# A change to a kernel

A Trainium2 kernel in raw Bass. Each change is traced through the code before it is run; then its result is given, and at the end why.

## The inputs

From the reference program:

~~~python
kernel_name = 'mk_decoder_preln_d2_seqx_r8_31b36b'
~~~

The reference program's inputs, by name, type and shape:

~~~text
x: float32 [2, 512, 128]
ctx_2048: float32 [2, 77, 256]
mask_BxS2_ik0: int32 [2, 77]
mask_BxS2_if0: int32 [2, 77]
L0_attn_wq: float32 [128, 128]
L0_attn_wk: float32 [128, 128]
L0_attn_wv: float32 [128, 128]
L0_attn_wo: float32 [128, 128]
L0_attn_rf: float32 [32, 8]
L0_xattn_b: float32 [1]
L0_ffn_clip_x: float32 [1]
L0_ffn_clip_down: float32 [1]
L0_ffn_w_gate: float32 [352, 128]
L0_ffn_w_up: float32 [352, 128]
L0_ffn_w_down: float32 [128, 352]
L1_attn_Wq: float32 [128, 128]
L1_attn_Wk: float32 [128, 128]
L1_attn_Wv: float32 [128, 128]
L1_attn_ln_gamma: float32 [128]
L1_attn_ln_beta: float32 [128]
L1_xattn_W_in: float32 [128, 128]
L1_xattn_b_in: float32 [128]
L1_xattn_g_res: float32 [128]
L1_xattn_g_init: float32 [256]
L1_ffn_wg: float32 [128, 8]
L1_ffn_w1: float32 [8, 128, 256]
L1_ffn_w3: float32 [8, 128, 256]
L1_ffn_w2: float32 [8, 256, 128]
~~~

## The kernel

This version passes the check below. Parts that the changes do not touch are left out, as marked.

~~~python
import math
from contextlib import ExitStack
import numpy as np
import concourse.bass as bass
import concourse.mybir as mybir
ACT = mybir.ActivationFunctionType
ALU = mybir.AluOpType
AX = mybir.AxisListType
F32 = mybir.dt.float32
BF16 = mybir.dt.bfloat16
I32 = mybir.dt.int32
P = 128
B = 2
S = 512
D = 128
NT = B * S // P
TB = NT // B
H16, DH8 = 16, 8
M_RF = 32
FC = H16 * M_RF // P
HX, DX = 8, 16
SC = 77
CTX = 256
FF = 352
NFC = (FF + P - 1) // P
FFL = FF - (NFC - 1) * P
NE, HID, CAP = 8, 256, 512
EPS = 1e-5
MAGIC = 1.5 * 2.0 ** 23
QMAX = 127.0
TWO_PI = 6.2831850
DT = -math.log(-math.expm1(-0.001))
DECAY = math.exp(-DT)
BCOEF = math.exp(-0.001)
W9 = DH8 + 1
W17 = DX + 1
TERM_RUNS = ((0, 3, 0, 0, 0, 1), (3, 2, 1, 0, 0, 1), (5, 1, 2, 0, 0, 1))
NTERM = 6
KS = NTERM * DH8
HP = H16 // 2
NPAIR = B * HP
NPSTEP = 8
W18 = 2 * W9
POOL_STEPS = (0, 3, 6)
def shifted_before(i, by_pool):
    return sum(((n % NPSTEP) in POOL_STEPS) == by_pool for n in range(i))
SEL_J = 16
SEL_SHIFTS = (26, 22, 18, 14, 10, 6, 2, -2)
CONST = {}
_at = 0
for _name, _n in (("ident", P), ("halfpi", 1), ("eps", 1), ("eps2", 1), ("iota_p", 1), ("bd16", H16), ("bd8", HX), ("bd4", 4),
                  ("rowsel", P), ("group", P), ("lmat", SC), ("tri", SC), ("ones", P),
                  ("fold", W18), ("dist", 2 * S - P), ("iota_l", S)):
    CONST[_name] = (_at, _at + _n)
    _at += _n
NCONST = _at
def constants():
    c = np.zeros((P, NCONST), np.float32)
    p = np.arange(P)
    def put(name, a):
        lo, hi = CONST[name]
        c[:a.shape[0], lo:hi] = a
# ... lines 63 to 75 left out
    put("lmat", np.where(lag >= 0, DECAY ** np.maximum(lag, 0).astype(np.float64), 0.0))
    put("tri", lag >= 0)
    put("ones", np.ones((P, P)))
    put("dist", np.abs(p[:, None] - (np.arange(2 * S - P)[None] - (S - P))) / S * D ** -0.5)
    put("iota_l", np.tile(np.arange(S)[None], (P, 1)))
    return c
def build(nc, x_in, ctx_in, ctxkT_in, xmask_in, lens_in, wqkv0_in, wqk0_in, wo0_in, rf_in, bias0_in, clips_in,
          wgu_in, wd_in, wqkv1_in, gamma_in, beta_in, win_in, bin_in, gres_in, ginit_in,
          wg_in, w1_in, w3_in, w2_in, const_in, jbits_in, out, parts_dram, STOP=99):
    with ExitStack() as ctx:
        def sb(name, shape, dt=F32):
            return ctx.enter_context(nc.sbuf_tensor(name, shape, dt))
        def sem(name):
            return ctx.enter_context(nc.semaphore(name))
        psum = ctx.enter_context(nc.psum_tensor("psum", [P, 8, 512], F32))
        const = sb("const", [P, NCONST])
        def cst(name, rows=P):
            lo, hi = CONST[name]
            return const[0:rows, lo:hi]
# ... lines 95 to 97 left out
        tmp = sb("tmp", [P, NT, D])
        arena = sb("arena", [P, 5 * NT * P])
        stats = sb("stats", [P, NT, 6])
        mv = sb("mv", [P, NT, 2])
# ... lines 102 to 139 left out
        clipe = sb("clipe", [1, 2])
        clipf = sb("clipf", [1, 2])
        wgu = sb("wgu", [P, 2 * NFC * P + FF])
        wmax = sb("wmax", [P, 2 * NFC + 1])
        wscale = sb("wscale", [P, 2 * NFC + 1])
        winv = sb("winv", [P, 2 * NFC + 1])
        wq_bf = sb("wq_bf", [P, 2 * NFC * P + FF], BF16)
        wguT = sb("wguT", [P, 2 * NFC * P], BF16)
        wdT = sb("wdT", [P, NFC * P], BF16)
        wdrow = sb("wdrow", [1, P])
        wdscale = sb("wdscale", [P, P])
        amax = sb("amax", [P, 2])
        hmax = sb("hmax", [P, 2 * NFC])
        gmax = sb("gmax", [1, 2])
        gsc = sb("gsc", [1, 2, 2])
        act_sc = sb("act_sc", [P, 2, 2])
        iscale = sb("iscale", [P, 2 * NFC])
        xq = big[:, 4096:4608].bitcast(BF16)
        xqT = big[:, 4608:5120].bitcast(BF16)
        hf = arena[:, 0:NFC * NT * P].rearrange("p (c n) -> p c n", c=NFC)
        hq = arena[:, NFC * NT * P:].bitcast(BF16)[:, 0:NFC * NT * P].rearrange("p (c n) -> p c n", c=NFC)
        wqkv1 = sb("wqkv1", [P, 3 * D])
        heads = big[:, 0:8192].bitcast(BF16).rearrange("p (w h n) -> p w h n", w=2, h=HP)
        pT = big[:, 8192:16384].rearrange("p (s h k n) -> p s h k n", s=2, h=2, k=4)
        resid = arena[:, 0:2 * NT * P].rearrange("p (w n) -> p w n", w=2)
        part = arena[:, 2 * NT * P:].bitcast(BF16).rearrange("p (w k n) -> p w k n", w=2, k=3)
        vpad = sb("vpad", [P, NT, H16, 32])
        tw = ring
        oT1 = sg[:, 0:2, :]
        tmax = sb("tmax", [P, 8])
        gamma = sb("gamma", [P, D])
        beta = sb("beta", [P, D])
        win = sb("win", [P, D])
        bin_row = sg[0:1, 2, :]
        gres = sb("gres", [P, 1])
        ginit = sb("ginit", [SC, D])
        lens_i = sb("lens_i", [SC, B], I32)
        lens_f = sb("lens_f", [SC, B])
        bidx = sb("bidx", [SC, 2, B])
        bhit = arena[0:SC, 0:2 * S].rearrange("p (b n) -> p b n", b=B)
        bmask = arena[0:SC, 2 * S:3 * S]
        bcum = arena[0:SC, 3 * S:4 * S]
        onehot = sb("onehot", [SC, B, S])
        csum = sb("csum", [SC, B])
        csq = sg[0:SC, 3, 0:CTX]
        upd = sb("upd", [SC, B, D])
        depool = sb("depool", [SC, B, D])
        zeros = arena[0:SC, 4 * S:5 * S]
        wg = sb("wg", [P, NE])
        w1 = arena[:, 0:NE * HID].rearrange("p (e n) -> p e n", e=NE)
        w3 = arena[:, NE * HID:2 * NE * HID].rearrange("p (e n) -> p e n", e=NE)
        w2 = sb("w2", [P, NE, 2, D])
        smx = sb("smx", [P, NT])
        lg = sb("lg", [P, NT, NE])
        sc8 = sb("sc8", [P, NT, NE])
        sT = big[0:NE, 15 * NT * P:16 * NT * P]
        sbc = big[:, 0:NT * P]
        selw = big[:, NT * P:4 * NT * P].rearrange("p (k n) -> p k n", k=3)
        jbits = sb("jbits", [P, len(SEL_SHIFTS)], I32)
        thr = sb("thr", [P, 1], I32)
        cand = sb("cand", [P, 1], I32)
        cnt = sb("cnt", [P, 2])
        flag = sb("flag", [P, 1], BF16)
        digit = sb("digit", [P, 1], I32)
        need = sb("need", [P, 1])
        group_bf = sb("group_bf", [P, P], BF16)
        selmask = big[:, 4 * NT * P:5 * NT * P]
        smask = sb("smask", [P, NT, NE])
        ys = big[:, 5 * NT * P:7 * NT * P].rearrange("p (k t d) -> p k t d", k=2, t=NT)
        ysT = big[:, 7 * NT * P:9 * NT * P].rearrange("p (k n) -> p k n", k=2)
        hmoe = big[:, 9 * NT * P:15 * NT * P].rearrange("p (s k n) -> p s k n", s=3, k=2)
        in_x = [sem(f"in_x{b}") for b in range(B)]
        in_names = ["const_a", "const_b", "wqkv0", "wqk0", "wo0", "rf", "ctx", "ctxkT", "xmask", "bias0", "clips", "wgu",
                    "wqkv1", "gb", "win", "bin", "lens", "wg", "jbits"]
        loaded = {n: sem("in_" + n) for n in in_names}
        var_ready, std_ready, y_ready, yT_psum, yT_ready = (sem(n) for n in ("var_ready", "std_ready", "y_ready", "yT_psum", "yT_ready"))
        YT0 = (0, 2, None, 4, 6, 8)
        s = {n: sem(n) for n in (
            "dve_chain act_chain pool_chain identbf_ready rfbd_ready wf_psum wf_ready qkv_psum sq_ready v_ready nsq_ready fexp_ready vext_ready "
# ... lines 219 to 224 left out
            "scores_psum tw_ready shifted_pool shifted_dve oT1_ready o_psum t_psum p_ready pv_done wdb_used out1_ready lno_var lno_std x3_ready "
            "len_ready cs_psum hit_ready cnt_psum csq_ready cstd_ready upd_ready dep_psum dep_ready wing_ready onehot_ready e_psum "
            "x4_ready lg_psum lgm_ready lge_ready s_ready sT_psum sT_ready sbc_psum sbc_ready flag_ready digit_psum "
            "selmask_ready smaskT_psum smask_ready ys_ready ysT_psum ysT_ready ab_psum silu_ready h_ready "
# ... lines 229 to 231 left out
        bank = [psum[:, i, :] for i in range(8)]
        block = ctx.enter_context(nc.Block())
        @block.sync
        def _(sp):
# ... lines 236 to 241 left out
            sp.dma_start(wqk0[:, :, :], wqk0_in).then_inc(loaded["wqk0"], 16)
            sp.dma_start(const[:, n_a:], const_in[:, n_a:]).then_inc(loaded["const_b"], 16)
            sp.dma_start(wo0[:, :], wo0_in).then_inc(loaded["wo0"], 16)
            sp.dma_start(ctxkT[:, :, :], ctxkT_in).then_inc(loaded["ctxkT"], 16)
# ... lines 246 to 248 left out
            sp.dma_start(clips[:, :], clips_in).then_inc(loaded["clips"], 16)
            sp.dma_start(lens_i[:, :], lens_in).then_inc(loaded["lens"], 16)
            sp.dma_start(wgu[:, 0:2 * NFC * P].rearrange("p (c n) -> p c n", n=P),
                         wgu_in.rearrange("(c p) n -> p c n", p=P)).then_inc(loaded["wgu"], 16)
            sp.dma_start(wgu[:, 2 * NFC * P:], wd_in).then_inc(loaded["wgu"], 16)
            sp.dma_start(wqkv1[:, :], wqkv1_in).then_inc(loaded["wqkv1"], 16)
            def rows(v, n, r=P):
                return v.rearrange("(a n) -> a n", a=1).to_broadcast([r, n])
# ... lines 257 to 300 left out
        def _(pe):
            ident = cst("ident")
            def transpose_y(i):
                for b in range(B):
                    for t in range(TB * b, TB * b + TB):
                        pe.wait_ge(y_ready, NT * i + t + 1)
                        last = pe.transpose(bank[b][:, (t % TB) * P:(t % TB + 1) * P], y[:, t, :], ident)
                    last.then_inc(yT_psum, 1)
# ... lines 309 to 311 left out
            for w in range(2):
                pe.matmul(bank[4 + w], lhsT=wqk0[:, w, :], rhs=rf_bd[:, :, :], start=True, stop=True).then_inc(s["wf_psum"], 1)
            transpose_y(0)
            pe.wait_ge(loaded["wqkv0"], 16)
            for t in range(NT):
# ... lines 317 to 320 left out
                pe.matmul(bank[2 + t % 2][:, 0:3 * D], lhsT=yT[:, t * P:(t + 1) * P], rhs=wqkv0[:, :],
                          start=True, stop=True).then_inc(s["qkv_psum"], 1)
            pe.wait_ge(s["wf_ready"], 2)
            def project(u):
                if u >= 4:
                    pe.wait_ge(s["frac_ready"], u - 3)
                b, i = divmod(u, 2 * FC)
                if i < TB:
                    t = TB * b + i
                    l, r = yT[:, t * P:(t + 1) * P], wf[:, 1, :]
                else:
                    c = i - TB
                    l, r = wf[:, 0, c * P:(c + 1) * P], yT[:, b * S:(b + 1) * S]
                pe.matmul(bank[4 + u % 4], lhsT=l, rhs=r, start=True, stop=True).then_inc(s["proj_psum"], 1)
            def key_sums(b, c):
                pe.wait_ge(s["feat_ready"], 2 * (2 * FC * b + TB))
                for f in range(2):
                    for t in range(TB * b, TB * b + TB):
                        last = pe.matmul(bank[2 + b][:, (f * FC + c) * 36:(f * FC + c + 1) * 36],
                                         lhsT=kfeat[:, t, f, c * P:(c + 1) * P], rhs=vext0[:, t, 4 * c:4 * c + 4, :],
                                         start=(t == TB * b), stop=(t == TB * b + TB - 1))
                if c == FC - 1:
                    last.then_inc(s["kv_psum"], 1)
            def query_sums(b, c):
                pe.wait_ge(s["kv_ready"], b + 1)
                pe.wait_ge(s["feat_ready"], 2 * (2 * FC * b + TB + c + 1))
                if b:
                    pe.wait_ge(s["o_ready"], 1)
                for t in range(TB * b, TB * b + TB):
                    i = t % TB
                    for f in range(2):
                        last = pe.matmul(bank[i // 2][:, (i % 2) * H16 * W9 + c * 36:(i % 2) * H16 * W9 + (c + 1) * 36],
                                         lhsT=qfeat[:, c, f, t * P:(t + 1) * P],
                                         rhs=kv_bd[:, b, f * FC + c, :, :], start=(f == 0), stop=(f == 1))
                if c == FC - 1:
                    last.then_inc(s["qkvo_psum"], 1)
            def turn_o(b):
                pe.wait_ge(s["o_ready"], b + 1)
                for t in range(TB * b, TB * b + TB):
                    last = pe.transpose(bank[2 + b][:, (t % TB) * P:(t % TB + 1) * P], tmp[:, t, :], ident)
                last.then_inc(s["oT_psum"], 1)
            for u in range(4):
                project(u)
            pe.wait_ge(s["vext_ready"], 2)
            pe.wait_ge(yT_ready, YT0[0] + 2)
            for i in range(16):
                if i + 4 < 16:
                    project(i + 4)
                if 4 <= i < 8:
                    key_sums(0, i - 4)
                elif 8 <= i < 12:
                    query_sums(0, i - 8)
                elif i >= 12:
                    key_sums(1, i - 12)
            turn_o(0)
            pe.wait_ge(s["frac_ready"], 16)
            pe.wait_ge(loaded["const_b"], 16)
            for c in range(FC):
                query_sums(1, c)
                if c == 0:
                    pe.wait_ge(s["len_ready"], 1)
                    pe.matmul(bank[6][0:SC, 0:B], lhsT=cst("tri", SC), rhs=lens_f[:, :], start=True, stop=True).then_inc(s["cs_psum"], 1)
                elif c == 2:
                    for b in range(B):
                        pe.wait_ge(s["hit_ready"], b + 1)
                        pe.matmul(bank[6 + b][0:SC, :], lhsT=cst("ones", SC)[:, 0:SC], rhs=bhit[:, b, :],
                                  start=True, stop=True).then_inc(s["cnt_psum"], 1)
            pe.wait_ge(loaded["wo0"], 16)
            for b in range(B):
                if b:
                    turn_o(1)
                    pe.wait_ge(s["identbf_ready"], 1)
                    pe.wait_ge(s["wq_ready"], 1)
                    pe.wait_ge(s["onehot_ready"], 2)
                    wps = bank[6].bitcast(BF16)
                    for c in range(2 * NFC):
                        last = pe.transpose(wps[:, c * P:(c + 1) * P], wq_bf[:, c * P:(c + 1) * P], ident_bf[:, :])
                    last.then_inc(s["wT_psum"], 1)
                    wps = bank[7].bitcast(BF16)
                    for c in range(NFC):
                        n = P if c < NFC - 1 else FFL
                        at = 2 * NFC * P + c * P
                        last = pe.transpose(wps[0:n, c * P:(c + 1) * P], wq_bf[:, at:at + n], ident_bf[:, :])
                    last.then_inc(s["wT_psum"], 1)
                    pe.transpose(bank[2][0:1, 0:P], wscale[:, 2 * NFC:2 * NFC + 1], ident).then_inc(s["wdrow_psum"], 1)
                pe.wait_ge(s["oT_ready"], b + 1)
                for t in range(TB * b, TB * b + TB):
                    last = pe.matmul(bank[4 + b][:, (t % TB) * D:(t % TB + 1) * D], lhsT=oT[:, t * P:(t + 1) * P], rhs=wo0[:, :],
                                     start=True, stop=True)
                last.then_inc(s["wo_psum"], 1)
            pe.wait_ge(s["wdrow_ready"], 1)
            pe.matmul(bank[2][:, P:2 * P], lhsT=cst("ones", 1), rhs=wdrow[:, :], start=True, stop=True).then_inc(s["wdb_psum"], 1)
            if STOP >= 2:
                transpose_y(1)
                pe.wait_ge(s["kx_ready"], 1)
                pe.wait_ge(s["vx_ready"], 2)
                def x_scores(t):
                    if t % TB == 0:
                        pe.wait_ge(yT_ready, YT0[1] + t // TB + 1)
                    if t >= 2:
                        pe.wait_ge(s["sx_read"], t - 1)
                    for g in range(2):
                        last = pe.matmul(bank[2 + 2 * (t % 2) + g][:, 0:4 * SC], lhsT=yT[:, t * P:(t + 1) * P],
                                         rhs=kx_bd[:, t // TB, 4 * g:4 * g + 4, :], start=True, stop=True)
                    last.then_inc(s["sx_psum"], 1)
                def x_turn(t):
                    pe.wait_ge(s["px_ready"], t + 1)
                    if t >= 1:
                        pe.wait_ge(s["pxT_ready"], t)
                    for h in range(HX):
                        last = pe.transpose(bank[6 + h // 4][0:SC, (h % 4) * P:(h % 4 + 1) * P], lx[:, t % 3, h, :], ident)
                    last.then_inc(s["pxT_psum"], 1)
                def x_values(t):
                    pe.wait_ge(s["pxT_ready"], t + 1)
                    if t >= 2:
                        pe.wait_ge(s["ox_used"], t - 1)
                    for h in range(HX):
                        last = pe.matmul(bank[t % 2][:, h * W17:(h + 1) * W17], lhsT=pxT[:, t % 2, h * P:(h + 1) * P],
                                         rhs=vx[:, t // TB, h, :], start=True, stop=True)
                    last.then_inc(s["ox_psum"], 1)
                pe.wait_ge(s["wT_ready"], 2)
# ... lines 442 to 452 left out
            if STOP >= 3:
                pe.wait_ge(s["amax_ready"], 1)
                pe.transpose(bank[2][0:1, 0:P], amax[:, 0:1], ident).then_inc(s["amaxT_psum"], 1)
                pe.wait_ge(s["gsc_ready"], 1)
                pe.matmul(bank[3][:, 0:2], lhsT=cst("ones", 1), rhs=gsc[:, 0, :], start=True, stop=True).then_inc(s["gscb_psum"], 1)
                xps = [bank[b].bitcast(BF16) for b in range(B)]
                for b in range(B):
# ... lines 460 to 464 left out
                for u in range(2 * NFC):
# ... lines 466 to 469 left out
                    for w in range(2):
                        last = pe.matmul(bank[2 + 2 * (u % 3) + w], lhsT=wguT[:, (w * NFC + c) * P:(w * NFC + c + 1) * P],
                                         rhs=xqT[:, b * S:(b + 1) * S], start=True, stop=True)
                    last.then_inc(s["gu_psum"], 1)
                pe.wait_ge(s["hmax_ready"], 1)
                pe.transpose(bank[0][0:1, 0:P], amax[:, 1:2], ident).then_inc(s["hmaxT_psum"], 1)
                pe.wait_ge(s["gsh_ready"], 1)
                pe.matmul(bank[1][:, 0:2], lhsT=cst("ones", 1), rhs=gsc[:, 1, :], start=True, stop=True).then_inc(s["gshb_psum"], 1)
                for b in range(B):
                    pe.wait_ge(s["hq_ready"], b + 1)
# ... lines 480 to 485 left out
            if STOP >= 4:
                transpose_y(3)
                pe.wait_ge(loaded["wqkv1"], 16)
                for b in range(B):
                    pe.wait_ge(yT_ready, YT0[3] + b + 1)
                    for w in range(2):
                        pe.matmul(bank[2 + 2 * b + w], lhsT=wqkv1[:, w * D:(w + 1) * D], rhs=yT[:, b * S:(b + 1) * S],
                                  start=True, stop=True).then_inc(s["q1_psum"], 1)
                for b in range(B):
                    for t in range(TB * b, TB * b + TB):
                        last = pe.matmul(bank[6 + b][:, (t % TB) * D:(t % TB + 1) * D], lhsT=yT[:, t * P:(t + 1) * P],
                                         rhs=wqkv1[:, 2 * D:3 * D], start=True, stop=True)
                    last.then_inc(s["v1_psum"], 1)
                pe.wait_ge(s["vpad_ready"], 4)
                pe.wait_ge(s["upd_ready"], 1)
                pe.matmul(bank[6][0:SC, 0:B * D], lhsT=cst("lmat", SC), rhs=upd[:, :, :], start=True, stop=True).then_inc(s["dep_psum"], 1)
                pe.wait_ge(s["dep_ready"], 1)
                pe.wait_ge(s["heads_loaded"], 2 * 2 * NTERM * 16)
                def scores(i):
                    if i >= 4:
                        pe.wait_ge(s["tw_ready"], i - 2)
                    pair, q = i // NPSTEP, (i % NPSTEP) // 2
                    b, hp = divmod(pair, HP)
                    for a in range(2):
                        rows = slice(64 * a, 64 * a + KS)
                        pe.matmul(bank[(i + a) % 4], lhsT=heads[rows, 0, hp, b * S + q * P:b * S + (q + 1) * P],
                                  rhs=heads[rows, 1, hp, b * S:(b + 1) * S], start=True, stop=True).then_inc(s["scores_psum"], 1)
                def turn(i):
                    by_pool = i % NPSTEP in POOL_STEPS
                    pe.wait_ge(s["shifted_pool"] if by_pool else s["shifted_dve"], shifted_before(i, by_pool) + 1)
                    if i >= 2:
                        pe.wait_ge(s["p_ready"], i - 1)
                    for k in range(4):
                        last = pe.transpose(bank[4 + i % 2][:, k * P:(k + 1) * P], tw[:, i % 8, k * P:(k + 1) * P], ident)
                    last.then_inc(s["t_psum"], 1)
                def values(pair, a):
                    b, hp = divmod(pair, HP)
                    pe.wait_ge(s["p_ready"], NPSTEP * pair + NPSTEP - 1 + a)
                    if a == 0 and pair >= 2:
                        pe.wait_ge(s["out1_ready"], pair - 1)
                    for k in range(4):
                        last = pe.matmul(bank[6 + pair % 2][32 * k:32 * k + 32, :], lhsT=vpad[:, b * TB + k, 2 * hp + a, :],
                                         rhs=pT[:, pair % 2, a, k, :], start=(a == 0), stop=(a == 1), tile_position=(0, 32 * k))
                    last.then_inc(s["pv_done"], 1)
                def fold(pair):
                    pe.wait_ge(s["oT1_ready"], pair + 1)
                    for q in range(4):
                        last = pe.matmul(bank[6 + pair % 2][:, q * W18:(q + 1) * W18], lhsT=oT1[:, pair % 2, q * P:(q + 1) * P],
                                         rhs=cst("fold"), start=True, stop=True)
                    last.then_inc(s["o_psum"], 1)
                scores(0)
# ... lines 537 to 550 left out
            if STOP >= 5:
# ... lines 552 to 554 left out
                for b in range(B):
                    pe.matmul(bank[2 + b], lhsT=cst("ones", 1), rhs=bin_row, start=True, stop=False)
                    for t in range(TB * b, TB * b + TB):
                        pe.matmul(bank[2 + b][:, (t % TB) * D:(t % TB + 1) * D], lhsT=onehot[:, b, (t % TB) * P:(t % TB + 1) * P],
# ... lines 559 to 566 left out
            if STOP >= 6:
                transpose_y(5)
                pe.wait_ge(loaded["wg"], 16)
                for t in range(NT):
                    if t % TB == 0:
                        pe.wait_ge(yT_ready, YT0[5] + t // TB + 1)
                    last = pe.matmul(bank[2][:, t * NE:(t + 1) * NE], lhsT=yT[:, t * P:(t + 1) * P], rhs=wg[:, :],
                                     start=True, stop=True)
                last.then_inc(s["lg_psum"], 1)
                pe.wait_ge(s["s_ready"], 1)
# ... lines 577 to 580 left out
                for b in range(B):
                    pe.wait_ge(s["sT_ready"], b + 1)
                    pe.matmul(bank[5 + b], lhsT=cst("rowsel", NE), rhs=sT[:, b * S:(b + 1) * S], start=True, stop=True).then_inc(s["sbc_psum"], 1)
                def turn_ys(e):
                    pe.wait_ge(s["ys_ready"], e + 1)
                    for b in range(B):
                        if e >= 1:
                            pe.wait_ge(s["ysT_ready"], 2 * e - 1 + b)
                        for t in range(TB * b, TB * b + TB):
                            last = pe.transpose(bank[b][:, (t % TB) * P:(t % TB + 1) * P], ys[:, e % 2, t, :], ident)
                        last.then_inc(s["ysT_psum"], 1)
                def hidden(e, u):
                    c, b = divmod(u, 2)
                    g = 4 * e + u
                    pe.wait_ge(s["ysT_ready"], 2 * e + b + 1)
                    if g >= 2:
                        pe.wait_ge(s["h_ready"], g - 1)
                    for w, ww in enumerate((w1, w3)):
                        last = pe.matmul(bank[2 + 2 * (u % 2) + w], lhsT=ww[:, e, c * P:(c + 1) * P],
                                         rhs=ysT[:, e % 2, b * S:(b + 1) * S], start=True, stop=True)
                    last.then_inc(s["ab_psum"], 1)
                def down(e):
                    pe.wait_ge(s["h_ready"], 4 * e + 4)
                    if e >= 1:
                        pe.wait_ge(s["acc_done"], 2 * e)
                    for b in range(B):
                        for t in range(TB * b, TB * b + TB):
                            for c in range(2):
                                last = pe.matmul(bank[6 + b][:, (t % TB) * D:(t % TB + 1) * D], lhsT=hmoe[:, e % 3, c, t * P:(t + 1) * P],
                                                 rhs=w2[:, e, c, :], start=(c == 0), stop=(c == 1))
                        last.then_inc(s["w2_psum"], 1)
# ... lines 612 to 615 left out
                for r in range(len(SEL_SHIFTS)):
                    pe.wait_ge(s["flag_ready"], r + 1)
                    pe.matmul(bank[7][:, r:r + 1], lhsT=group_bf[:, :], rhs=flag[:, :], start=True, stop=True).then_inc(s["digit_psum"], 1)
                    e, u = divmod(r + 1, 4)
                    if u == 2:
# ... lines 621 to 645 left out
        def _(act):
            links = [0]
            def link(ins):
                links[0] += 1
                ins.then_inc(s["act_chain"], 1)
                act.wait_ge(s["act_chain"], links[0])
            def copy(o, i):
                return act.activation(o, i, ACT.Copy)
            def norm(i, turn=True, scale=1.0, bias="eps"):
                if i == 0:
                    act.wait_ge(loaded["const_a"], 16)
                for b in range(B):
                    h = slice(TB * b, TB * (b + 1))
                    act.wait_ge(var_ready, 2 * i + b + 1)
                    act.activation(std[:, h], mv[:, h, 1], ACT.Sqrt, scale=scale, bias=cst(bias)).then_inc(std_ready, 1)
                if turn:
                    for b in range(B):
                        act.wait_ge(yT_psum, YT0[i] + b + 1)
                        copy(yT[:, b * S:(b + 1) * S], bank[b]).then_inc(yT_ready, 1)
# ... lines 665 to 676 left out
            for u in range(16):
# ... lines 678 to 683 left out
                act.activation(o[0], frac[:, u % 3, :], ACT.Sin, scale=TWO_PI).then_inc(s["feat_ready"], 1)
                act.activation(o[1], fabs[:, u % 3, :], ACT.Sin, scale=-TWO_PI, bias=cst("halfpi")).then_inc(s["feat_ready"], 1)
            for b in range(B):
                act.wait_ge(s["oT_psum"], b + 1)
# ... lines 688 to 718 left out
            if STOP >= 4:
# ... lines 720 to 736 left out
                for b in range(B):
                    act.activation(csq[:, :], ctx_sb[:, b, :], ACT.Square, accum_out=csum[:, b:b + 1]).then_inc(s["csq_ready"], 1)
                    act.wait_ge(s["csq_ready"], b + 1)
                act.activation(csum[:, :], csum[:, :], ACT.Sqrt, scale=1.0 / CTX, bias=cst("eps", SC)).then_inc(s["cstd_ready"], 1)
                for i in range(NPSTEP * NPAIR + NPSTEP):
                    pair, j = divmod(i, NPSTEP)
# ... lines 743 to 751 left out
                act.wait_ge(s["lno_var"], 1)
                act.activation(std[:, :], mv[:, :, 1], ACT.Sqrt, bias=cst("eps")).then_inc(s["lno_std"], 1)
            if STOP >= 5:
                norm(4, scale=1.0 + EPS, bias="eps2")
# ... lines 756 to 764 left out
                def copy_ysT(e):
                    for b in range(B):
                        act.wait_ge(s["ysT_psum"], 2 * e + b + 1)
                        copy(ysT[:, e % 2, b * S:(b + 1) * S], bank[b]).then_inc(s["ysT_ready"], 1)
# ... lines 769 to 780 left out
        def _(pool):
            links = [0]
            def link(ins):
                links[0] += 1
                ins.then_inc(s["pool_chain"], 1)
                pool.wait_ge(s["pool_chain"], links[0])
            if STOP >= 2:
                pool.wait_ge(loaded["const_a"], 16)
                pool.wait_ge(loaded["ctxkT"], 16)
                for b in range(B):
                    ins = pool.tensor_tensor(kx_bd[:, b, :, :], ctxkT[:, b, :].unsqueeze(1).to_broadcast([P, HX, SC]),
                                             cst("bd8").unsqueeze(2).to_broadcast([P, HX, SC]), ALU.mult)
                ins.then_inc(s["kx_ready"], 1)
                pool.wait_ge(loaded["ctx"], 16)
# ... lines 795 to 797 left out
            if STOP >= 4:
                pool.memset(vpad[:, :, :, :], 0.0).then_inc(s["vpad_ready"], 1)
                pool.wait_ge(s["vpad_ready"], 1)
                ones = vpad[:, :, :, :].rearrange("p t (h a) c -> p (t h) a c", a=2)
                pool.memset(ones[:, :, 0, DH8:W9], 1.0)
                pool.memset(ones[:, :, 1, W9 + DH8:W18], 1.0).then_inc(s["vpad_ready"], 1)
                for t in range(NT):
                    pool.wait_ge(s["nmx_ready"], t + 1)
                    pool.tensor_tensor(lx[:, t % 3, :, :], lx[:, t % 3, :, :], nmx[:, t % 3, :].unsqueeze(2).to_broadcast([P, HX, SC]),
                                       ALU.add).then_inc(s["lx_ready"], 1)
                for i in range(NPSTEP * NPAIR):
                    if i % NPSTEP not in POOL_STEPS:
# ... lines 810 to 821 left out
        def _(dve):
            links = [0]
            def link(ins):
                links[0] += 1
                ins.then_inc(s["dve_chain"], 1)
                dve.wait_ge(s["dve_chain"], links[0])
            def stats_of(src, b):
                for t in range(TB * b, TB * b + TB):
                    last = dve.bn_stats(stats[:, t, :], src[:, t, :])
                return last
            def moments(b):
                for t in range(TB * b, TB * b + TB):
                    last = dve.bn_aggr(mv[:, t, :], stats[:, t, :])
                return last
            def norm_stats(b):
                link(stats_of(x, b))
                moments(b).then_inc(var_ready, 1)
            def norm_rows(i, b):
                h = slice(TB * b, TB * (b + 1))
                dve.wait_ge(std_ready, 2 * i + b + 1)
                link(dve.reciprocal(rstd[:, h], std[:, h]))
                for t in range(TB * b, TB * b + TB):
                    dve.tensor_scalar(y[:, t, :], x[:, t, :], mv[:, t, 0:1], rstd[:, t:t + 1], ALU.subtract,
                                      ALU.mult).then_inc(y_ready, 1)
            def quantise(dst, src, inv):
                if inv is not None:
                    link(dve.tensor_scalar(src, src, inv, QMAX, ALU.mult, ALU.min))
                else:
                    link(dve.tensor_scalar(src, src, QMAX, None, ALU.min))
                link(dve.tensor_scalar(src, src, -QMAX - 1.0, MAGIC, ALU.max, ALU.add))
                return dve.tensor_scalar(dst, src, MAGIC, None, ALU.subtract)
            dve.wait_ge(loaded["const_a"], 16)
            dve.wait_ge(loaded["rf"], 16)
            dve.scalar_tensor_tensor(rf_bd[:, :, :], rf[:, :].unsqueeze(1).to_broadcast([P, H16, M_RF]), 1.0 / (2 * math.pi),
                                     cst("bd16").unsqueeze(2).to_broadcast([P, H16, M_RF]), ALU.mult, ALU.mult).then_inc(s["rfbd_ready"], 1)
            dve.tensor_copy(ident_bf[:, :], cst("ident")).then_inc(s["identbf_ready"], 1)
            for b in range(B):
                dve.wait_ge(in_x[b], 16)
                norm_stats(b)
            for b in range(B):
                norm_rows(0, b)
            for t in range(NT):
                dve.wait_ge(s["sq_ready"], t + 1)
                dve.tensor_reduce(nsq[:, t, :], sq[:, t % 2, :].rearrange("p (h d) -> p h d", d=DH8), AX.X, ALU.add).then_inc(s["nsq_ready"], 1)
            dve.wait_ge(s["fexp_ready"], 1)
            link(dve.tensor_scalar(fscale[:, :, :], fscale[:, :, :], M_RF ** -0.5, None, ALU.mult))
            dve.wait_ge(s["v_ready"], NT)
            k_sc = fscale[:, :, H16:2 * H16]
            dve.tensor_tensor(vext0[:, :, :, 0:DH8], v_tok[:, :, :].rearrange("p t (h d) -> p t h d", h=H16),
                              k_sc.unsqueeze(3).to_broadcast([P, NT, H16, DH8]), ALU.mult).then_inc(s["vext_ready"], 1)
            dve.tensor_copy(vext0[:, :, :, DH8:W9], k_sc.unsqueeze(3)).then_inc(s["vext_ready"], 1)
            def kv(b):
                dve.wait_ge(s["kv_psum"], b + 1)
                dve.tensor_tensor(kv_bd[:, b, :, :, :], bank[2 + b][:, 0:2 * FC * 36].rearrange("p (c g d) -> p c g d", g=4, d=W9),
                                  cst("bd4").unsqueeze(1).unsqueeze(3).to_broadcast([P, 2 * FC, 4, W9]), ALU.mult).then_inc(s["kv_ready"], 1)
            def o_parts(b):
                dve.wait_ge(s["qkvo_psum"], b + 1)
                q_sc = fscale[:, TB * b:TB * (b + 1), 0:H16]
                sums = psum[:, 0:2, 0:2 * H16 * W9].rearrange("p a (g d) -> p a g d", d=W9)
                for a in range(2):
                    last = dve.tensor_tensor(zden[:, 2 * a:2 * a + 2, :], sums[:, a, :, DH8].rearrange("p (t h) -> p t h", t=2),
                                             q_sc[:, 2 * a:2 * a + 2, :], ALU.mult)
                link(last)
                link(dve.tensor_scalar(zden[:, :, :], zden[:, :, :], 1e-6, None, ALU.max))
                link(dve.reciprocal(zrec[:, :, :], zden[:, :, :]))
                link(dve.tensor_tensor(zfac[:, :, :], zrec[:, :, :], q_sc, ALU.mult))
                for a in range(2):
                    ins = dve.tensor_tensor(tmp[:, TB * b + 2 * a:TB * b + 2 * a + 2, :].rearrange("p t (h d) -> p (t h) d", h=H16),
                                            sums[:, a, :, 0:DH8],
                                            zfac[:, 2 * a:2 * a + 2, :].rearrange("p t h -> p (t h)").unsqueeze(2).to_broadcast([P, 2 * H16, DH8]),
                                            ALU.mult)
                ins.then_inc(s["o_ready"], 1)
            def whole_turns(u):
                dve.wait_ge(s["proj_psum"], u + 1)
                if u >= 2:
                    dve.wait_ge(s["frac_ready"], u - 1)
                dve.tensor_scalar(turns[:, u % 2, :], bank[4 + u % 4], MAGIC, MAGIC, ALU.add, ALU.subtract).then_inc(s["turns_ready"], 1)
            whole_turns(0)
            for u in range(16):
                if u >= 3:
                    dve.wait_ge(s["feat_ready"], 2 * (u - 2))
                dve.wait_ge(s["turns_ready"], u + 1)
                dve.tensor_tensor(frac[:, u % 3, :], bank[4 + u % 4], turns[:, u % 2, :], ALU.subtract).then_inc(s["frac_ready"], 1)
                if u + 1 < 16:
                    whole_turns(u + 1)
                dve.wait_ge(s["frac_ready"], u + 1)
                dve.tensor_scalar(fabs[:, u % 3, :].bitcast(I32), frac[:, u % 3, :].bitcast(I32), 0x7FFFFFFF, None,
                                  ALU.bitwise_and).then_inc(s["fabs_ready"], 1)
                if u == 9:
                    kv(0)
                elif u == 13:
                    o_parts(0)
            kv(1)
            nw = 2 * NFC * P
            dve.wait_ge(loaded["wgu"], 32)
            dve.tensor_reduce(wmax[:, 0:2 * NFC], wgu[:, 0:nw].rearrange("p (c n) -> p c n", n=P), AX.X, ALU.max, apply_absolute_value=True)
            link(dve.tensor_reduce(wmax[:, 2 * NFC:], wgu[:, nw:], AX.X, ALU.max, apply_absolute_value=True))
            link(dve.tensor_scalar(wscale[:, :], wmax[:, :], 1.0 / QMAX, None, ALU.mult))
            link(dve.reciprocal(winv[:, :], wscale[:, :]))
            dve.tensor_tensor(wgu[:, 0:nw].rearrange("p (c n) -> p c n", n=P), wgu[:, 0:nw].rearrange("p (c n) -> p c n", n=P),
                              winv[:, 0:2 * NFC].unsqueeze(2).to_broadcast([P, 2 * NFC, P]), ALU.mult)
            link(dve.tensor_scalar(wgu[:, nw:], wgu[:, nw:], winv[:, 2 * NFC:], None, ALU.mult))
            quantise(wq_bf[:, :], wgu[:, :], None).then_inc(s["wq_ready"], 1)
            dve.wait_ge(loaded["xmask"], 16)
            dve.wait_ge(loaded["bias0"], 16)
            link(dve.tensor_copy(xmask_f[:, :], xmask_i[:, :]))
            link(dve.tensor_scalar(xmask_f[:, :], xmask_f[:, :], 1.0, 1e30, ALU.subtract, ALU.mult))
            link(dve.tensor_scalar(xbias[:, :, :].rearrange("p b n -> p (b n)"), xmask_f[:, :], bias0[:, 0:1], None, ALU.add))
            dve.wait_ge(loaded["lens"], 16)
            dve.wait_ge(loaded["const_b"], 16)
            dve.wait_ge(loaded["win"], 48)
            dve.tensor_copy(lens_f[:, :], lens_i[:, :]).then_inc(s["len_ready"], 1)
            dve.wait_ge(s["cs_psum"], 1)
            dve.tensor_scalar(bidx[:, 0, :], bank[6][0:SC, 0:B], -1.0, None, ALU.add)
            link(dve.tensor_scalar(bidx[:, 1, :], bank[6][0:SC, 0:B], S - 1.0, None, ALU.add))
            link(dve.memset(zeros[:, :], 0.0))
            for b in range(B):
                link(dve.tensor_scalar(bhit[:, b, :], cst("iota_l", SC), bidx[:, 0, b:b + 1], None, ALU.is_equal))
                dve.scalar_tensor_tensor(bhit[:, b, :], cst("iota_l", SC), bidx[:, 1, b:b + 1], bhit[:, b, :], ALU.is_equal,
                                         ALU.add).then_inc(s["hit_ready"], 1)
            for b in range(B):
                dve.wait_ge(s["cnt_psum"], b + 1)
                link(dve.tensor_scalar(bmask[:, :], bank[6 + b][0:SC, :], 1.0, None, ALU.min))
                link(dve.tensor_tensor_scan(bcum[:, :], bmask[:, :], zeros[:, :], 0.0, ALU.add, ALU.add))
                link(dve.tensor_scalar(bcum[:, :], bcum[:, :], -1.0, 0.0, ALU.add, ALU.max))
                link(dve.tensor_scalar(bcum[:, :], bcum[:, :], SC - 1.0, None, ALU.min))
                dve.tensor_scalar(onehot[:, b, :], bcum[:, :], cst("iota_p", SC), None, ALU.is_equal).then_inc(s["onehot_ready"], 1)
            o_parts(1)
            def add_psum(b, first_bank, done):
                xs = x[:, TB * b:TB * (b + 1), :]
                dve.tensor_tensor(xs, xs, bank[first_bank + b].rearrange("p (t d) -> p t d", t=TB), ALU.add).then_inc(done, 1)
            dve.wait_ge(s["wo_psum"], 1)
            add_psum(0, 4, s["x0_ready"])
            dve.wait_ge(s["x0_ready"], 1)
            norm_stats(0)
            dve.wait_ge(s["wdrow_psum"], 1)
            dve.tensor_copy(wdrow[:, :], bank[2][0:1, 0:P]).then_inc(s["wdrow_ready"], 1)
            dve.wait_ge(s["wo_psum"], 2)
            add_psum(1, 4, s["x0_ready"])
            norm_rows(1, 0)
            dve.wait_ge(s["x0_ready"], 2)
            norm_stats(1)
            dve.wait_ge(s["wdb_psum"], 1)
            dve.tensor_copy(wdscale[:, :], bank[2][:, P:2 * P]).then_inc(s["wdb_used"], 1)
            if STOP >= 2:
                norm_rows(1, 1)
                def x_out(t):
                    dve.wait_ge(s["ox_psum"], t + 1)
                    o = bank[t % 2][:, 0:HX * W17].rearrange("p (h d) -> p h d", d=W17)
                    link(dve.reciprocal(xrec[:, :].unsqueeze(2), o[:, :, DX:W17]))
                    dve.tensor_tensor(tmp[:, t, :].rearrange("p (h d) -> p h d", h=HX), o[:, :, 0:DX],
                                      xrec[:, :].unsqueeze(2).to_broadcast([P, HX, DX]), ALU.mult).then_inc(s["ox_used"], 1)
                    dve.wait_ge(s["ox_used"], t + 1)
                    dve.tensor_tensor(x[:, t, :], x[:, t, :], tmp[:, t, :], ALU.add).then_inc(s["x1_ready"], 1)
                    dve.wait_ge(s["x1_ready"], t + 1)
                    link(dve.bn_stats(stats[:, t, :], x[:, t, :]))
                    ins = dve.bn_aggr(mv[:, t, :], stats[:, t, :])
                    if t == NT - 1:
                        ins.then_inc(var_ready, 2)
                for t in range(NT):
# ... lines 982 to 986 left out
                    dve.tensor_tensor(l.rearrange("p (g h) n -> p g h n", g=2),
                                      psum[:, b0:b0 + 2, 0:4 * SC].rearrange("p g (h n) -> p g h n", n=SC),
                                      xbias[:, t // TB, :].unsqueeze(1).unsqueeze(1).to_broadcast([P, 2, 4, SC]), ALU.add).then_inc(s["sx_read"], 1)
                    dve.wait_ge(s["sx_read"], t + 1)
                    dve.tensor_reduce(nmx[:, t % 3, :], l, AX.X, ALU.max, negate=True).then_inc(s["nmx_ready"], 1)
                    if t >= 3:
                        x_out(t - 3)
                for t in range(NT - 3, NT):
                    x_out(t)
                dve.wait_ge(s["clip_exp"], 1)
                link(dve.tensor_scalar(clipf[:, :], clipe[:, :], 1.0, None, ALU.add))
                link(dve.reciprocal(clipf[:, :], clipf[:, :]))
            if STOP >= 3:
                for b in range(B):
                    norm_rows(2, b)
                def scale_of(k, src_bank, ready):
                    link(dve.tensor_reduce(gmax[:, k:k + 1], bank[src_bank][0:1, 0:P], AX.X, ALU.max))
                    link(dve.tensor_scalar(gsc[:, k, 0:1], gmax[:, k:k + 1], clipf[:, k:k + 1], 1.0 / QMAX, ALU.mult, ALU.mult))
                    dve.reciprocal(gsc[:, k, 1:2], gsc[:, k, 0:1]).then_inc(ready, 1)
                dve.wait_ge(y_ready, 3 * NT)
                dve.tensor_reduce(amax[:, 0:1], y[:, :, :], AX.XY, ALU.max, apply_absolute_value=True).then_inc(s["amax_ready"], 1)
                dve.wait_ge(s["amaxT_psum"], 1)
                scale_of(0, 2, s["gsc_ready"])
# ... lines 1010 to 1017 left out
                for u in range(2 * NFC):
# ... lines 1019 to 1023 left out
                    dve.wait_ge(s["hf_ready"], u + 1)
                    last = dve.tensor_reduce(hmax[:, u:u + 1], h, AX.X, ALU.max, apply_absolute_value=True)
                link(last)
                dve.tensor_reduce(amax[:, 1:2], hmax[:, :], AX.X, ALU.max).then_inc(s["hmax_ready"], 1)
# ... lines 1028 to 1033 left out
                for b in range(B):
# ... lines 1035 to 1037 left out
                    link(dve.scalar_tensor_tensor(ts_, bank[2 + b].rearrange("p (t d) -> p t d", t=TB), act_sc[:, 1, 0:1],
                                                  wdscale[:, :].unsqueeze(1).to_broadcast([P, TB, D]), ALU.mult, ALU.mult))
                    dve.tensor_tensor(xs, xs, ts_, ALU.add).then_inc(s["x2_ready"], 1)
                    if STOP >= 4:
                        dve.wait_ge(s["x2_ready"], b + 1)
                        norm_stats(b)
            if STOP >= 4:
# ... lines 1045 to 1065 left out
                def divide(pair):
                    b, hp = divmod(pair, HP)
                    dve.wait_ge(s["o_psum"], pair + 1)
                    o = bank[6 + pair % 2][:, 0:TB * W18].rearrange("p (t a d) -> p t a d", t=TB, a=2)
                    den = nsq[:, TB * b:TB * (b + 1), 2 * hp:2 * hp + 2]
                    link(dve.reciprocal(den.unsqueeze(3), o[:, :, :, DH8:W9]))
                    dve.tensor_tensor(tmp[:, TB * b:TB * (b + 1), 2 * DH8 * hp:2 * DH8 * (hp + 1)].rearrange("p t (a d) -> p t a d", a=2),
                                      o[:, :, :, 0:DH8], den.unsqueeze(3).to_broadcast([P, TB, 2, DH8]), ALU.mult).then_inc(s["out1_ready"], 1)
                for i in range(NPSTEP * NPAIR + 1):
# ... lines 1075 to 1082 left out
                    if i < NPSTEP * NPAIR:
# ... lines 1084 to 1086 left out
                        at = (S - P) - ((i % NPSTEP) // 2) * P
                        dve.tensor_tensor_reduce(out=tw[:, i % 8, :], in0=bank[i % 4], in1=cst("dist")[:, at:at + S], scale=1.0,
                                                 scalar=-3.0e38, op0=ALU.mult, op1=ALU.max,
                                                 accum_out=tmax[:, i % 8:i % 8 + 1]).then_inc(s["tw_ready"], 1)
# ... lines 1091 to 1102 left out
                for b in range(B):
# ... lines 1104 to 1107 left out
                    for t in range(TB * b, TB * b + TB):
                        last = dve.scalar_tensor_tensor(tmp[:, t, :], tmp[:, t, :], rstd[:, t:t + 1], beta[:, :], ALU.mult, ALU.add)
                    link(last)
                    dve.tensor_tensor(x[:, h, :], x[:, h, :], tmp[:, h, :], ALU.add).then_inc(s["x3_ready"], 1)
                    if STOP >= 5:
                        dve.wait_ge(s["x3_ready"], b + 1)
# ... lines 1114 to 1124 left out
            if STOP >= 6:
                dve.tensor_copy(group_bf[:, :], cst("group"))
                dve.wait_ge(s["lg_psum"], 1)
                lgp = bank[2][:, 0:NT * NE].rearrange("p (t e) -> p t e", e=NE)
                link(dve.tensor_reduce(smx[:, :], lgp, AX.X, ALU.max))
                dve.tensor_tensor(lg[:, :, :], lgp, smx[:, :].unsqueeze(2).to_broadcast([P, NT, NE]), ALU.subtract).then_inc(s["lgm_ready"], 1)
                dve.wait_ge(s["lge_ready"], 1)
                link(dve.tensor_reduce(smx[:, :], lg[:, :, :], AX.X, ALU.add))
                link(dve.reciprocal(smx[:, :], smx[:, :]))
                dve.tensor_tensor(sc8[:, :, :], lg[:, :, :], smx[:, :].unsqueeze(2).to_broadcast([P, NT, NE]), ALU.mult).then_inc(s["s_ready"], 1)
# ... lines 1135 to 1139 left out
                def h_product(g):
                    e, u = divmod(g, 4)
                    c, b = divmod(u, 2)
                    dve.wait_ge(s["silu_ready"], g + 1)
                    if u == 0 and e >= 3:
                        dve.wait_ge(s["w2_psum"], 2 * (e - 2))
                    dve.tensor_tensor(hmoe[:, e % 3, c, b * S:(b + 1) * S], bank[3 + 2 * (u % 2)], sg[:, u, :], ALU.mult).then_inc(s["h_ready"], 1)
                def add_expert(e):
                    for b in range(B):
                        dve.wait_ge(s["w2_psum"], 2 * e + b + 1)
                        if b == 0 and e >= 1:
                            dve.wait_ge(s["acc_done"], 2 * e)
                        for t in range(TB * b, TB * b + TB):
                            ins = dve.scalar_tensor_tensor(x[:, t, :], bank[6 + b][:, (t % TB) * D:(t % TB + 1) * D], smask[:, t, e:e + 1],
                                                           x[:, t, :], ALU.mult, ALU.add)
                        ins.then_inc(s["acc_done"], 1)
                for r, sh in enumerate(SEL_SHIFTS):
# ... lines 1157 to 1170 left out
                link(dve.scalar_tensor_tensor(selw[:, 1, :], selw[:, 2, :], need[:, 0:1], selw[:, 1, :], ALU.is_le, ALU.mult))
                dve.tensor_tensor(selmask[:, :], selw[:, 0, :], selw[:, 1, :], ALU.add).then_inc(s["selmask_ready"], 1)
                h_product(10)
                h_product(11)
# ... lines 1175 to 1188 left out
def kernel(**inputs):
# ... lines 1190 to 1192 left out
    def pad_rows(w):
        return np.concatenate([w, w[:NFC * P - FF]], axis=0)
# ... lines 1195 to 1198 left out
    data = {
# ... lines 1200 to 1207 left out
        "rf": np.tile(a["L0_attn_rf"].T, (H16, 1)),
# ... lines 1209 to 1228 left out
    for name, v in data.items():
        v = np.ascontiguousarray(v)
        arrays["in_" + name] = v
        args.append(nc.dram_tensor("in_" + name, v.shape, mybir.dt.from_np(v.dtype), kind="ExternalInput").ap())
    res = nc.dram_tensor("out_x", (B, S, D), F32, kind="ExternalOutput").ap()
    parts = nc.dram_tensor("qk_parts", (2, 3, P, NT * P), BF16, kind="Internal").ap()
# ... lines 1235 to 1237 left out
STOP = 6
~~~

## The check

Each version is built for the chip and then run in the instruction-level simulator with its race detector on. The run must end, and the outputs must be finite and agree with the reference within bounds. A version can fail by a data race, a semaphore race, a deadlock, NaN or inf, wrong values, a read of memory that it has not written, or a refusal by the build. The simulator fills memory that was never written with NaN and refuses most reads of bytes that still belong to an earlier tile.

## Change 1, to the kernel above

~~~diff
--- before.py
+++ after.py
@@ -176,7 +176,8 @@
         lens_i = sb("lens_i", [SC, B], I32)
         lens_f = sb("lens_f", [SC, B])
         bidx = sb("bidx", [SC, 2, B])
-        bhit = arena[0:SC, 0:2 * S].rearrange("p (b n) -> p b n", b=B)
+        bhit = arena[0:SC, 0:S].bitcast(BF16).rearrange("p (b n) -> p b n", b=B)
+        ones_bf = sb("ones_bf", [SC, SC], BF16)
         bmask = arena[0:SC, 2 * S:3 * S]
         bcum = arena[0:SC, 3 * S:4 * S]
         onehot = sb("onehot", [SC, B, S])
@@ -372,18 +373,18 @@
                     query_sums(0, i - 8)
                 elif i >= 12:
                     key_sums(1, i - 12)
+                if i == 7:
+                    pe.wait_ge(loaded["const_b"], 16)
+                    pe.wait_ge(s["len_ready"], 1)
+                    pe.matmul(bank[3][0:SC, S - B:S], lhsT=cst("tri", SC), rhs=lens_f[:, :], start=True, stop=True).then_inc(s["cs_psum"], 1)
             turn_o(0)
             pe.wait_ge(s["frac_ready"], 16)
-            pe.wait_ge(loaded["const_b"], 16)
             for c in range(FC):
                 query_sums(1, c)
                 if c == 0:
-                    pe.wait_ge(s["len_ready"], 1)
-                    pe.matmul(bank[6][0:SC, 0:B], lhsT=cst("tri", SC), rhs=lens_f[:, :], start=True, stop=True).then_inc(s["cs_psum"], 1)
-                elif c == 2:
                     for b in range(B):
                         pe.wait_ge(s["hit_ready"], b + 1)
-                        pe.matmul(bank[6 + b][0:SC, :], lhsT=cst("ones", SC)[:, 0:SC], rhs=bhit[:, b, :],
+                        pe.matmul(bank[6 + b][0:SC, :], lhsT=ones_bf[:, :], rhs=bhit[:, b, :],
                                   start=True, stop=True).then_inc(s["cnt_psum"], 1)
             pe.wait_ge(loaded["wo0"], 16)
             for b in range(B):
@@ -896,6 +897,10 @@
                 if u >= 2:
                     dve.wait_ge(s["frac_ready"], u - 1)
                 dve.tensor_scalar(turns[:, u % 2, :], bank[4 + u % 4], MAGIC, MAGIC, ALU.add, ALU.subtract).then_inc(s["turns_ready"], 1)
+            dve.wait_ge(loaded["lens"], 16)
+            dve.wait_ge(loaded["const_b"], 16)
+            dve.tensor_copy(ones_bf[:, :], cst("ones", SC)[:, 0:SC])
+            dve.tensor_copy(lens_f[:, :], lens_i[:, :]).then_inc(s["len_ready"], 1)
             whole_turns(0)
             for u in range(16):
                 if u >= 3:
@@ -911,6 +916,14 @@
                     kv(0)
                 elif u == 13:
                     o_parts(0)
+            dve.wait_ge(s["cs_psum"], 1)
+            dve.tensor_scalar(bidx[:, 0, :], bank[3][0:SC, S - B:S], -1.0, None, ALU.add)
+            link(dve.tensor_scalar(bidx[:, 1, :], bank[3][0:SC, S - B:S], S - 1.0, None, ALU.add))
+            for b in range(B):
+                link(dve.tensor_scalar(bmask[:, :], cst("iota_l", SC), bidx[:, 0, b:b + 1], None, ALU.is_equal))
+                dve.scalar_tensor_tensor(bhit[:, b, :], cst("iota_l", SC), bidx[:, 1, b:b + 1], bmask[:, :], ALU.is_equal,
+                                         ALU.add).then_inc(s["hit_ready"], 1)
+            link(dve.memset(zeros[:, :], 0.0))
             kv(1)
             nw = 2 * NFC * P
             dve.wait_ge(loaded["wgu"], 32)
@@ -927,18 +940,7 @@
             link(dve.tensor_copy(xmask_f[:, :], xmask_i[:, :]))
             link(dve.tensor_scalar(xmask_f[:, :], xmask_f[:, :], 1.0, 1e30, ALU.subtract, ALU.mult))
             link(dve.tensor_scalar(xbias[:, :, :].rearrange("p b n -> p (b n)"), xmask_f[:, :], bias0[:, 0:1], None, ALU.add))
-            dve.wait_ge(loaded["lens"], 16)
-            dve.wait_ge(loaded["const_b"], 16)
             dve.wait_ge(loaded["win"], 48)
-            dve.tensor_copy(lens_f[:, :], lens_i[:, :]).then_inc(s["len_ready"], 1)
-            dve.wait_ge(s["cs_psum"], 1)
-            dve.tensor_scalar(bidx[:, 0, :], bank[6][0:SC, 0:B], -1.0, None, ALU.add)
-            link(dve.tensor_scalar(bidx[:, 1, :], bank[6][0:SC, 0:B], S - 1.0, None, ALU.add))
-            link(dve.memset(zeros[:, :], 0.0))
-            for b in range(B):
-                link(dve.tensor_scalar(bhit[:, b, :], cst("iota_l", SC), bidx[:, 0, b:b + 1], None, ALU.is_equal))
-                dve.scalar_tensor_tensor(bhit[:, b, :], cst("iota_l", SC), bidx[:, 1, b:b + 1], bhit[:, b, :], ALU.is_equal,
-                                         ALU.add).then_inc(s["hit_ready"], 1)
             for b in range(B):
                 dve.wait_ge(s["cnt_psum"], b + 1)
                 link(dve.tensor_scalar(bmask[:, :], bank[6 + b][0:SC, :], 1.0, None, ALU.min))
~~~

### Trace

1. The diff, hunk by hunk.
- Hunk 1: `bhit` becomes a bf16 view of `arena[0:SC, 0:S]`, shape [77, 2, 512]. New tensor `ones_bf`, [77, 77] bf16.
- Hunk 2 (PE): the `tri` matmul moves to loop trip `i == 7`, target `bank[3][0:SC, 510:512]`, with its waits on `const_b` and `len_ready`. The count matmuls into banks 6 and 7 move from `c == 2` to `c == 0` and take `ones_bf`.
- Hunk 3 (DVE): waits on `lens` and `const_b`, then copies into `ones_bf` and `lens_f`, ahead of `whole_turns(0)`.
- Hunk 4 (DVE): `bidx` from bank 3, the hit loop with `bmask` as scratch, and the `zeros` memset, between the `u` loop and `kv(1)`.
- Hunk 5: the old block goes. Its waits on `lens`, `const_b` and `cs_psum` reappear earlier; the wait on `win` stays.

2. Shapes and operands. `arena[0:SC, 0:S]` is 512 fp32 = 2048 bytes = 1024 bf16, so 512 per batch, matching `iota_l`. `bmask` starts at fp32 column 1024, `bcum` at 1536, `zeros` at 2048: no overlap with `bhit`. Hits are 0 or 1, exact in bf16. Both matmul operands are bf16 in SBUF, K = 77, N = 512, one bank. `ones_bf` adds 154 bytes per partition; no space sum is needed.

3. Who writes `ones_bf` before PE reads it? The DVE copy carries no increment. It follows the `const_b` wait, and `ones` lies in `const`. PE reads it after `hit_ready`, raised by a much later DVE instruction, with `link` waits and the `frac_ready` self-waits between. The copy is long complete by that chain. `lens_f` is covered directly by `len_ready` = 1.

4. Can the early waits deadlock? DVE's copy needs only two DMAs from SP, whose printed `dma_start` lines show no wait on compute; some SP lines are left out. PE at `i == 7` waits `len_ready`, raised before `whole_turns(0)`. DVE waits `cs_psum` after `u = 15`, by which time PE has issued `project(15)` at `i = 11`, past `i == 7`. PE waits `hit_ready` after `query_sums(1, 0)`, which needs `kv_ready` 2, `o_ready` 1 and `feat_ready` 2·(8+4+0+1) = 26. DVE raises `hit_ready` before `kv(1)`, and `kv(1)` needs `kv_psum` 2 from `key_sums(1, 3)` at `i = 15`, which needs `feat_ready` 24 only. No cycle forms.

5. Bank 3 before the new matmul. The qkv matmuls write `bank[2 + t % 2][:, 0:384]`; t = 7 lands in bank 3. Its readers are ACT lines that are left out. PE has passed `pe.wait_ge(s["vext_ready"], 2)`, which DVE raises after `v_ready` reaches 8 and `fexp_ready` 1. The same waits protect `key_sums(0, 0)` writing bank 2 at `i = 4`, and `v_ready` = 8 includes t = 7. Bank 3 is free at `i == 7`.

6. Does `start=True` on the `tri` matmul break a group? The Trainium skill, "PSUM — Partial Sum Buffer", states that a first matmul clears the written-bits, not the data, of the bank on the quadrants it writes. `key_sums(1, ·)` begins at `i = 12`, so no group is open in bank 3 at `i == 7`. Those groups write columns up to (7+1)·36 = 288, so columns 510:512 keep their data, readable by DVE.

7. Does DVE read bank 3 while PE writes it? The new reads:
`dve.wait_ge(s["cs_psum"], 1)`, then two `tensor_scalar` on `bank[3][0:SC, S - B:S]`.
PE writes bank 3 over all 128 partitions in `key_sums(1, c)`, at `i` = 12, 13, 14, 15, and increments `kv_psum` to 2 only on the last matmul of c = 3. DVE waits for that value inside `kv(1)`, which stands after the new reads. What DVE knows of PE at the reads:
- `cs_psum` 1: the matmul at `i == 7`.
- `proj_psum` 16 in `whole_turns(15)`: `project(15)` at `i = 11`.
- `kv_psum` 1 at `u == 9`: `i = 7`.
- `qkvo_psum` 1 in `o_parts(0)` at `u == 13`: `query_sums(0, 3)` at `i = 11`.
- `feat_ready` 26 at `u = 15`: an ACT count, resting on DVE's own `frac` and `fabs`; the ACT waits there are left out.

The latest PE point known is the end of `i = 11`. Nothing printed places the reads after trips 12 to 15.

8. The other direction: does PE wait for the reads? `key_sums(1, c)` waits only `feat_ready` ≥ 2·(8+4) = 24, which ACT reaches after u = 11. That depends on DVE trip 11, not on anything after the loop. The two sets of accesses are unordered in both directions. They share no bytes (columns 0:288 against 510:512), but the same PSUM page states that two engines on one bank and quadrant collide even on disjoint columns, so the guard must be by bank. Partitions 0 to 76 cover quadrants 0 to 2, all written by the 128-partition matmuls. In time, PE probably finishes its 32 small matmuls while DVE runs trips 12 to 15, but no semaphore says so. This is a PSUM bank conflict.

9. The `bmask` scratch. For b = 0, `link` orders the write of `bmask` before `scalar_tensor_tensor` reads it. For b = 1 the write of `bmask` directly follows that read with no DVE wait on `hit_ready`: a same-engine write after read. The DVE queue is strict FIFO in issue, which does not establish completion; the Trainium skill does not say that such a pair is safe. It is a second possible report, met after the reads of step 7. The later write of `bmask` follows `cnt_psum`, which implies `hit_ready` b+1, plus many links.

10. Earlier use of `arena`. `bhit`, `bmask` and `zeros` are now written before `kv(1)` and the weight quantisation. Whether a layer-0 buffer used earlier aliases these bytes rests on declarations that are left out. If one does, it could add a further race at this same point.

11. Banks 6 and 7 at `c == 0`. They last held `project(14)` and `project(15)`, read by DVE up to `frac` 16. `pe.wait_ge(s["frac_ready"], 16)` precedes the loop, and `hit_ready` follows it. DVE reads them after `cnt_psum`. `turn_o(1)` overwrites bank 3 after `o_ready` 2, far behind the linked `bidx` reads.

12. Weighing. Build legality, initialisation and the wait graph hold on the printed lines. The first fault is the `bidx` read of bank 3, unordered against `key_sums(1, ·)` on every schedule, since the `kv_psum` 2 wait comes only afterwards. The unlinked rewrite of `bmask` ranks second and is of the same class. A pass would need a detector that judges PSUM by bytes and tolerates the same-engine pair. The forecast is a data race, as a bank conflict on bank 3.

Verdict before the run: it fails with a data race (chance of passing: 15 in 100).

### Result

The version failed with a data race.

~~~text
PsumBankConflict: PSUM bank conflict (core 0): DVE READ(psum) and the earlier PE WRITE(psum) both use PSUM bank 3, partitions 0-31, and nothing orders them: the earlier instruction is PE instruction #128 and engine DVE is only synchronized with PE instructions through #99.
Prior Instruction I-304 :  PE Matmult out=[dt.float32@psum_set+1788:[[4096, 128], [1, 36]]] in=[dt.float32@vext0_set+684:[[1152, 128], [1, 36]], dt.float32@big_set+4992:[[16384, 128], [1, 128]]] start_tensor_calc=True stop_tensor_calc=False tile_size=(128, 128) tile_position=(0, 0) 
Current Instruction I-3478 : DVE TensorScalarPtr wait:S[cs_psum]>=1 out=[dt.float32@bidx_set:[[4, 77], [1, 2]]] in=[dt.float32@psum_set+2046:[[4096, 77], [1, 2]], -1] op0=AluOpType.add reverse0=False op1=AluOpType.bypass reverse1=False apply_transpose=False is_tensor_scalar_addr=False is_scalar_tensor_tensor=False is_tensor_tensor_scan=False negate_second_output=False 
~~~

## Trying a fix

Steps 7 and 8 found this: DVE I-3478 reads bank 3 with PE #128 (I-304, column 252, from `key_sums(1, 3)`) unordered, DVE being synchronized with PE only through #99. Waiting for `kv_psum` 2 before the reads orders all those writes. Step 9's `bmask` rewrite gets its wait too.

~~~diff
--- before.py
+++ after.py
@@ -918,4 +918,5 @@
                     o_parts(0)
             dve.wait_ge(s["cs_psum"], 1)
+            dve.wait_ge(s["kv_psum"], 2)
             dve.tensor_scalar(bidx[:, 0, :], bank[3][0:SC, S - B:S], -1.0, None, ALU.add)
             link(dve.tensor_scalar(bidx[:, 1, :], bank[3][0:SC, S - B:S], S - 1.0, None, ALU.add))
@@ -924,4 +925,5 @@
                 dve.scalar_tensor_tensor(bhit[:, b, :], cst("iota_l", SC), bidx[:, 1, b:b + 1], bmask[:, :], ALU.is_equal,
                                          ALU.add).then_inc(s["hit_ready"], 1)
+                dve.wait_ge(s["hit_ready"], b + 1)
             link(dve.memset(zeros[:, :], 0.0))
             kv(1)
~~~

`kv_psum` reaches 2 on the last bank 3 matmul of trip 15, which needs no later DVE work, so no cycle forms. Columns 510:512 keep their data, and `turn_o(1)` writes the bank only after `o_ready` 2. The `hit_ready` waits match its increments. The remaining risk is a left-out alias of `arena`, whose early reuse the bank conflict may have hidden; the original order makes that unlikely. Chance of passing: 83 in 100.

The patched version passed the check.

The run confirms that both waits together pass; it does not separate them or prove the `hit_ready` wait necessary, and the patched version was not run on a chip. The order cures the fault, but the reads and the hit loop can no longer overlap `key_sums(1, c)`. The printed lines also allow linked reads right after `kv(0)`: `project(15)` awaits `frac_ready` 12 before those writes. That placement was not run. The `arena` worry was a guess at left-out declarations.

## Why change 1 failed

The rule, from the message and the Trainium skill, "PSUM — Partial Sum Buffer": two engines on one bank and quadrant must be ordered, disjoint columns included. On a chip an overlap in time raises `PSUM_COLLISION` and can corrupt the read (not run).

The original used bank 6, written after `frac_ready` 16 and rewritten only after `hit_ready`.

The trace in hindsight. Steps 7 and 8 decided it, and both hold. Steps 4, 5, 7 and 10 rested partly on left-out SP, ACT or declaration lines. Step 8's timing remark was a guess. Step 9 stays open: the patched version puts a wait before the `bmask` rewrite. The patched version still writes bank 3 at `i == 7`, and writes `bhit`, `bmask` and `zeros` before `kv(1)`'s own instruction, so the doubts of steps 5 and 10 drew no report from the checker.

To carry over. When a small matmul result moves into spare columns of a PSUM bank that other matmuls use, list every access that another engine makes to that bank in a quadrant that the reader touches, and find the semaphore that places the reader before or after each one. The wait on the result's own matmul does not order the read against later writes to the bank.
